# Neighbourhood-attention score evacuation in the overlapped images: PSUM copy on ScalarE, bias add on GpSimd, strip pipeline one slot longer

A Trainium2 kernel in raw Bass, reviewed for correctness before it was run.

## The reference

~~~python
import numpy as np
import jax
import jax.numpy as jnp
def _softmax(x, axis=-1):
    return jax.nn.softmax(x, axis=axis)
def _gelu(x):
    return jax.nn.gelu(x, approximate=True)
def _silu(x):
    return jax.nn.silu(x)
def _sigmoid(x):
    return jax.nn.sigmoid(x)
def _layernorm(x, axis=-1, eps=1e-05):
    m = jnp.mean(x, axis=axis, keepdims=True)
    v = jnp.var(x, axis=axis, keepdims=True)
    return (x - m) / jnp.sqrt(v + eps)
def _scatter_add(tgt, idx, src, axis=0):
    return tgt.at[idx].add(src)
def _segment_sum(src, seg, n):
    return jax.ops.segment_sum(src, seg, n)
kernel_name = 'mk_conv_attn_hybrid_d2_conv_nchw512_r4_bd6749'
def setup_inputs(seed: int=0):
    np.random.seed(seed)
    _w = jnp.asarray
    def _rec_inputs():
        import jax
        import jax.numpy as jnp
        _gk = jax.random.key(seed)
        x = -0.0003957 + 1 * jax.random.normal(jax.random.fold_in(_gk, 1), (8, 128, 56, 56), jnp.float32)
        return x
    x = _rec_inputs()
    def _L0_conv_setup():
        import jax, jax.numpy as jnp
        import numpy as np
        KSZ = 7
        HEADS = 16
        DIM = 128
        key = jax.random.key(seed)
        k0, k1, k2, k3 = jax.random.split(key, 4)
        B, C, H, W = (8, DIM, 56, 56)
        x = jax.random.normal(k0, (B, C, H, W), jnp.float32)
        qkv_w = jax.random.normal(k1, (3 * C, C), jnp.float32) * 0.02
        rpb = jax.random.normal(k2, (HEADS, 2 * KSZ - 1, 2 * KSZ - 1), jnp.float32) * 0.02
        proj_w = jax.random.normal(k3, (C, C), jnp.float32) * 0.02
        proj_b = jnp.zeros((C,), jnp.float32)
        return {'x': x, 'qkv_w': qkv_w, 'rpb': rpb, 'proj_w': proj_w, 'proj_b': proj_b}
    _L0_conv_all = _L0_conv_setup()
    _L0_conv_in = {k: v for k, v in _L0_conv_all.items() if k in ('qkv_w', 'rpb', 'proj_w', 'proj_b')}
    del _L0_conv_all
    def _L1_attn_setup():
        import jax, jax.numpy as jnp
        import numpy as np
        EMBED_DIM = 128
        NUM_HEADS = 8
        HEAD_DIM = EMBED_DIM // NUM_HEADS
        def _split_heads(x, B, S):
            return x.reshape(B, S, NUM_HEADS, HEAD_DIM).transpose(0, 2, 1, 3)
        key = jax.random.key(seed)
        ks = jax.random.split(key, 6)
        B, S, D = (2, 1024, EMBED_DIM)
        scale = 1.0 / np.sqrt(D)
        inputs = jax.random.normal(ks[0], (B, S, D), dtype=jnp.float32)
        Wq = jax.random.normal(ks[1], (D, D), dtype=jnp.float32) * scale
        Wk = jax.random.normal(ks[2], (D, D), dtype=jnp.float32) * scale
        Wv = jax.random.normal(ks[3], (D, D), dtype=jnp.float32) * scale
        Wo = jax.random.normal(ks[4], (D, D), dtype=jnp.float32) * scale
        zeros = jnp.zeros((D,), dtype=jnp.float32)
        return {'inputs': inputs, 'Wq': Wq, 'bq': zeros, 'Wk': Wk, 'bk': zeros, 'Wv': Wv, 'bv': zeros, 'Wo': Wo, 'bo': zeros}
    _L1_attn_all = _L1_attn_setup()
    _L1_attn_in = {k: v for k, v in _L1_attn_all.items() if k in ('Wq', 'bq', 'Wk', 'bk', 'Wv', 'bv', 'Wo', 'bo')}
    del _L1_attn_all
    def _L1_ffn_setup():
        import jax, jax.numpy as jnp
        import numpy as np
        BLOCK = 16
        NF4_TABLE = jnp.array([-1.0, -0.6961928009986877, -0.5250730514526367, -0.39491748809814453, -0.28444138169288635, -0.18477343022823334, -0.09105003625154495, 0.0, 0.07958029955625534, 0.16093020141124725, 0.24611230194568634, 0.33791524171829224, 0.44070982933044434, 0.5626170039176941, 0.7229568362236023, 1.0], dtype=jnp.float32)
        def _dequant_nf4(qidx, scales):
            w = NF4_TABLE[qidx].reshape(-1, BLOCK) * scales[:, None]
            return w.reshape(qidx.shape)
        key = jax.random.key(seed)
        k1, k2, k3, k4 = jax.random.split(key, 4)
        x = jax.random.normal(k1, (4, 2048, 128), dtype=jnp.float32)
        qidx = jax.random.randint(k2, (128, 128), 0, 16, dtype=jnp.int32)
        scales = jax.random.uniform(k3, (1024,), dtype=jnp.float32)
        W = jax.random.normal(k4, (128, 128), dtype=jnp.float32) * (1.0 / np.sqrt(512.0))
        return {'x': x, 'qidx': qidx, 'scales': scales, 'W': W}
    _L1_ffn_all = _L1_ffn_setup()
    _L1_ffn_in = {k: v for k, v in _L1_ffn_all.items() if k in ('qidx', 'scales', 'W')}
    del _L1_ffn_all
    return {'x': x, 'L0_conv_qkv_w': _L0_conv_in['qkv_w'], 'L0_conv_rpb': _L0_conv_in['rpb'], 'L0_conv_proj_w': _L0_conv_in['proj_w'], 'L0_conv_proj_b': _L0_conv_in['proj_b'], 'L1_attn_Wq': _L1_attn_in['Wq'], 'L1_attn_bq': _L1_attn_in['bq'], 'L1_attn_Wk': _L1_attn_in['Wk'], 'L1_attn_bk': _L1_attn_in['bk'], 'L1_attn_Wv': _L1_attn_in['Wv'], 'L1_attn_bv': _L1_attn_in['bv'], 'L1_attn_Wo': _L1_attn_in['Wo'], 'L1_attn_bo': _L1_attn_in['bo'], 'L1_ffn_qidx': _L1_ffn_in['qidx'], 'L1_ffn_scales': _L1_ffn_in['scales'], 'L1_ffn_W': _L1_ffn_in['W']}
def reference(x, L0_conv_qkv_w, L0_conv_rpb, L0_conv_proj_w, L0_conv_proj_b, L1_attn_Wq, L1_attn_bq, L1_attn_Wk, L1_attn_bk, L1_attn_Wv, L1_attn_bv, L1_attn_Wo, L1_attn_bo, L1_ffn_qidx, L1_ffn_scales, L1_ffn_W):
    import jax
    import jax.numpy as jnp
    def _L0_conv_ref(x, qkv_w, rpb, proj_w, proj_b):
        import jax, jax.numpy as jnp
        import numpy as np
        KSZ = 7
        HEADS = 16
        DIM = 128
        B, C, H, W = x.shape
        h, d = (HEADS, C // HEADS)
        scale = d ** (-0.5)
        r = KSZ // 2
        xf = x.transpose(0, 2, 3, 1)
        qkv = (xf @ qkv_w.T).reshape(B, H, W, 3, h, d).transpose(3, 0, 4, 1, 2, 5)
        q, k, v = (qkv[0] * scale, qkv[1], qkv[2])
        si = jnp.clip(jnp.arange(H) - r, 0, H - KSZ)
        sj = jnp.clip(jnp.arange(W) - r, 0, W - KSZ)
        ii = jnp.arange(H)
        jj = jnp.arange(W)
        logits = []
        for a in range(KSZ):
            ka = jnp.take(k, si + a, axis=2)
            bias_i = rpb[:, si + a - ii + (KSZ - 1)]
            for c in range(KSZ):
                kac = jnp.take(ka, sj + c, axis=3)
                bj = sj + c - jj + (KSZ - 1)
                l = jnp.einsum('bhijd,bhijd->bhij', q, kac) + bias_i[:, :, bj][None]
                logits.append(l)
        logits = jnp.stack(logits, axis=-1)
        attn = jax.nn.softmax(logits, axis=-1)
        out = jnp.zeros_like(q)
        t = 0
        for a in range(KSZ):
            va = jnp.take(v, si + a, axis=2)
            for c in range(KSZ):
                vac = jnp.take(va, sj + c, axis=3)
                out = out + attn[..., t, None] * vac
                t += 1
        out = out.transpose(0, 2, 3, 1, 4).reshape(B, H, W, C)
        y = out @ proj_w.T + proj_b
        return y.transpose(0, 3, 1, 2)
    def _L1_attn_ref(inputs, Wq, bq, Wk, bk, Wv, bv, Wo, bo):
        import jax, jax.numpy as jnp
        import numpy as np
        EMBED_DIM = 128
        NUM_HEADS = 8
        HEAD_DIM = EMBED_DIM // NUM_HEADS
        def _split_heads(x, B, S):
            return x.reshape(B, S, NUM_HEADS, HEAD_DIM).transpose(0, 2, 1, 3)
        B, S, D = inputs.shape
        q = _split_heads(inputs @ Wq + bq, B, S)
        k = _split_heads(inputs @ Wk + bk, B, S)
        v = _split_heads(inputs @ Wv + bv, B, S)
        scale = 1.0 / jnp.sqrt(jnp.asarray(HEAD_DIM, dtype=inputs.dtype))
        scores = jnp.einsum('bhqd,bhkd->bhqk', q, k) * scale
        weights = jax.nn.softmax(scores, axis=-1)
        attn = jnp.einsum('bhqk,bhkd->bhqd', weights, v)
        attn = attn.transpose(0, 2, 1, 3).reshape(B, S, D)
        return attn @ Wo + bo
    def _L1_ffn_ref(x, qidx, scales, W):
        import jax, jax.numpy as jnp
        import numpy as np
        BLOCK = 16
        NF4_TABLE = jnp.array([-1.0, -0.6961928009986877, -0.5250730514526367, -0.39491748809814453, -0.28444138169288635, -0.18477343022823334, -0.09105003625154495, 0.0, 0.07958029955625534, 0.16093020141124725, 0.24611230194568634, 0.33791524171829224, 0.44070982933044434, 0.5626170039176941, 0.7229568362236023, 1.0], dtype=jnp.float32)
        def _dequant_nf4(qidx, scales):
            w = NF4_TABLE[qidx].reshape(-1, BLOCK) * scales[:, None]
            return w.reshape(qidx.shape)
        w_lora = _dequant_nf4(qidx, scales)
        y = jnp.einsum('bsd,od->bso', x, w_lora)
        out = jnp.einsum('bsd,od->bso', y, W)
        return out
    def _gn(v, G=32, eps=1e-05):
        B_, C_, H_, W_ = v.shape
        g = v.reshape(B_, G, C_ // G, H_, W_)
        m = jnp.mean(g, axis=(2, 3, 4), keepdims=True)
        s = jnp.var(g, axis=(2, 3, 4), keepdims=True)
        return ((g - m) / jnp.sqrt(s + eps)).reshape(v.shape)
    def _ln_c(v, eps=1e-06):
        m = jnp.mean(v, axis=1, keepdims=True)
        s = jnp.var(v, axis=1, keepdims=True)
        return (v - m) / jnp.sqrt(s + eps)
    def _ln_t(v, eps=1e-05):
        m = jnp.mean(v, axis=-1, keepdims=True)
        s = jnp.var(v, axis=-1, keepdims=True)
        return (v - m) / jnp.sqrt(s + eps)
    def _to_tokens(v):
        B_, C_, H_, W_ = v.shape
        return v.reshape(B_, C_, H_ * W_).transpose(0, 2, 1)
    def _from_tokens(t, like):
        B_, C_, H_, W_ = like.shape
        return t.transpose(0, 2, 1).reshape(B_, C_, H_, W_)
    x = x + _L0_conv_ref(_gn(x), L0_conv_qkv_w, L0_conv_rpb, L0_conv_proj_w, L0_conv_proj_b)
    t = _to_tokens(x)
    t = t + _L1_attn_ref(_ln_t(t), L1_attn_Wq, L1_attn_bq, L1_attn_Wk, L1_attn_bk, L1_attn_Wv, L1_attn_bv, L1_attn_Wo, L1_attn_bo)
    t = t + _L1_ffn_ref(_ln_t(t), L1_ffn_qidx, L1_ffn_scales, L1_ffn_W)
    x = _from_tokens(t, x)
    return x
_drawn_inputs = setup_inputs
def setup_inputs(seed=0):
    import zlib
    import numpy as np
    out = dict(_drawn_inputs(seed))
    spreads = {'L0_conv_proj_b': (0.0, 0.1),
     'L1_attn_bq': (0.0, 0.671),
     'L1_attn_bk': (0.0, 0.8),
     'L1_attn_bv': (0.0, 0.1),
     'L1_attn_bo': (0.0, 0.1)}
    factors = {'L0_conv_qkv_w': 7.764, 'L0_conv_rpb': 8.0, 'L0_conv_proj_w': 7.777}
    for name, (base, spread) in spreads.items():
        noise = np.random.default_rng([zlib.crc32(name.encode()), seed]).standard_normal(out[name].shape)
        drawn = base * np.exp(spread * noise) if base else spread * noise
        out[name] = jnp.asarray(drawn.astype(out[name].dtype))
    for name, factor in factors.items():
        out[name] = (out[name] * factor).astype(out[name].dtype)
    return out
~~~

## The kernel before

This version passed the check below.

Parts that the change does not touch are left out, as marked.

~~~python
import collections
from contextlib import ExitStack
import numpy as np
import concourse.bass as bass
from concourse import mybir
F32 = mybir.dt.float32
BF16 = mybir.dt.bfloat16
I32 = mybir.dt.int32
ALU = mybir.AluOpType
ACT = mybir.ActivationFunctionType
AX = mybir.AxisListType
P = 128
SIDE = 56
TOK = SIDE * SIDE
BLK = 448
NBLK = TOK // BLK
KSZ = 7
NHEADS = 16
NDIM = P // NHEADS
QI, QJ = 2, 4
WI, WJ = QI + KSZ - 1, QJ + KSZ - 1
KEYS = WI * WJ
UNITS = SIDE // QJ
STRIPS = SIDE // QI
PADJ = KSZ // 2
WIDE = SIDE + 2 * PADJ
VROW = SIDE * 2
MASKED = -1.0e30
ROW_TYPES = [0, 1, 2, 3, 4, 5, STRIPS - 2, STRIPS - 1]
KPAD = 96
AHEADS = 8
ADIM = P // AHEADS
GH = 4
GROUPS = AHEADS // GH
CHUNKS = -(-TOK // P)
LAST = TOK - (CHUNKS - 1) * P
Q_PARTS = [0, 1, 2, 0, 1, 0]
K_PARTS = [0, 0, 0, 1, 1, 2]
ROWS = len(Q_PARTS) * ADIM
ROWSM = ROWS + 3
AUNITS = GROUPS * NBLK
ST_BANKS, MAX_BANK, MAX_BANKS, SUM_BANK, SIDE_BANK = 3, 3, 3, 6, 7
QT = 32
QTILES = GH * BLK // P
KBLK = 512
WHOLE = TOK // KBLK
REST = TOK - WHOLE * KBLK
PACK = KBLK // REST
MAXES = QTILES * WHOLE + -(-QTILES // PACK)
MAX_CHUNKS = 21
# ... lines 51 to 53 left out
FIRST_STEPS = max_steps(0).start
# ... lines 55 to 62 left out
VE = ADIM + 1
VCOLS = GH * VE
Q_SLOTS = [0, 1, 2, 0, 1, 2, 0, 1, 2, 3, 0, 1, 2, 3]
PERIOD, FIRST_STRIP = 9, 39
PIECES = [(0, 5), (5, 10), (10, UNITS)]
BLOCK_STRIPS = STRIPS // NBLK
BLOCK_ROWS = BLK // SIDE
SIDE_READER = {"gn_mean": "dve", "gn_var": "act", "k1": "dve", "v1": "act", "q1": "act", "scores": "dve",
# ... lines 71 to 73 left out
class Plan:
# ... lines 75 to 119 left out
    def fix(self, t, sub, task, i):
        if task in SIDE_READER:
            assert (t, sub) not in self.taken, (t, sub, task, self.taken[t, sub])
            self.taken[t, sub] = (task, i)
        self.at[t, sub].append((task, i))
# ... lines 125 to 127 left out
            t, sub = t + sub, 1 - sub
        self.fix(t, sub, task, i)
        return t
    def front(self):
        for j in range(NBLK - 1):
            self.fix(8 + j, 0, "stats", j)
        self.fix(20, 0, "stats", NBLK - 1)
        self.fix(21, 0, "gn_sums", 0)
        for s in range(STRIPS):
            t = FIRST_STRIP + PERIOD * s
            for n in range(3):
                self.fix(t + n, 0, "scores", 3 * s + n)
            self.fix(t + 3, 0, "maxima", s)
            self.fix(t + 4, 0, "subtract", s)
            self.fix(t + 5, 1, "exponentials", s)
            self.fix(t + 6, 0, "halve_sum", s)
            self.fix(t + 7, 0, "sum_up", s)
            self.fix(t + 2 * PERIOD - 1, 1, "gather", s)
            self.fix(t + 8, 0, "invert_strip", s)
            self.fix(t + 8, 1, "normalise", s)
            for c in range(4):
                self.fix(t + PERIOD + 3 + c, 0, "turn", 4 * s + c)
            self.fix(t + 2 * PERIOD - 1, 0, "values", s)
            self.fix(t - 5, 1, "roll_keys", s)
            self.fix(t - 4, 0, "spread_queries", s)
            self.fix(t + (PERIOD if s else 0), 0, "load_windows", s)
        self.place(22, "gn_mean", 0)
        self.place(23, "gn_var", 0)
        for j in range(NBLK):
            self.fix(24 + j, 1, "norm", j)
            t = self.place(25 + j, "v1", j)
            self.fix(t + 1, 1, "store_v1", j)
# ... lines 160 to 262 left out
def window_row(strip):
    return min(max(QI * strip - KSZ // 2, 0), SIDE - WI)
def row_type(strip):
    return strip if strip < 2 else 2 + (strip - 2) % 4 if strip < STRIPS - 2 else strip - STRIPS + len(ROW_TYPES)
def ring_runs(rows):
# ... lines 268 to 296 left out
def hybrid_block(nc, images, x, consts, qkv_wT, rpb, proj_wT, proj_b, Wq, bq, Wk, bk, Wv, bv, Wo, bo,
                 qidx, scales, WT, out):
    vT_dram = nc.dram_tensor("vT_padded", (SIDE * WIDE, P), F32, kind="Internal").ap()
    q_dram = nc.dram_tensor("q_dram", (images, 3, P, TOK), BF16, kind="Internal").ap()
    k_dram = nc.dram_tensor("k_dram", (images, 3, P, TOK), BF16, kind="Internal").ap()
    v_dram = nc.dram_tensor("v_dram", (images, GROUPS, P, CHUNKS, VCOLS), F32, kind="Internal").ap()
    xv = x.rearrange("b c y x -> b c (y x)")
    yv = out.rearrange("b c y x -> b c (y x)")
    with ExitStack() as ctx:
        def sb(name, shape, dt=F32):
            return ctx.enter_context(nc.sbuf_tensor(name, shape, dt))
        def sem(name):
            return ctx.enter_context(nc.semaphore(name))
        C = sb("C", [P, consts.shape[1]])
# ... lines 311 to 323 left out
        X = sb("X", [P, TOK])
        KP = sb("KP", [P, GROUPS, GH, TOK], BF16)
        QP = sb("QP", [P, max(Q_SLOTS) + 1, GH * BLK], BF16)
        VA = sb("VA", [P, GROUPS, CHUNKS * VCOLS + 32])
        PB = [sb(f"PB{n}", [P, GH, BLK]) for n in range(2)]
# ... lines 329 to 337 left out
        XN = sb("XN", [P, 2, BLK])
        Kn = sb("Kn", [P, 2, BLK])
        KR = sb("KR", [P, WI, WIDE])
        Qn = sb("Qn", [P, 2, BLK])
        QB = sb("QB", [P, UNITS, P])
        SC = sb("SC", [P, 2, UNITS, KEYS])
        VTs = SC[:, 1, :, :].rearrange("p u k -> p (u k)")[:, 0:4 * P].rearrange("p (c e) -> p c e", c=4)
        HS = sb("HS", [P, UNITS, KEYS // 2])
        NM = sb("NM", [P, 16])
        SUMS = sb("SUMS", [P, 2, 16])
        PT = sb("PT", [P, UNITS, P])
        VP = sb("VP", [P, UNITS, P])
        PVM = sb("PVM", [P, GH, UNITS, QI * QJ])
        On = sb("On", [P, 2, BLK])
        XL, SQ, SD = sb("XL", [P, BLK]), sb("SQ", [P, BLK]), sb("SD", [P, BLK])
        k_full, q_full, rest = sb("k_full", [P, BLK]), sb("q_full", [P, BLK]), sb("rest", [P, BLK])
        k_parts, q_parts = sb("k_parts", [P, 3, BLK], BF16), sb("q_parts", [P, 3, BLK], BF16)
        VS = sb("VS", [P, 4, GROUPS * GH, VE])
# ... lines 356 to 360 left out
        strip_buffers = [SC[:, n, :, :] for n in range(2)] + [
            PB[n].rearrange("p h t -> p (h t)")[:, 0:UNITS * KEYS].rearrange("p (u k) -> p u k", u=UNITS) for n in range(2)]
        lower_row, upper_row = (C[:, n:n + 1] for n in (consts.shape[1] - 2, consts.shape[1] - 1))
        PS = ctx.enter_context(nc.psum_tensor("PS", [P, 8, 512], F32))
        early_in, weights_in = sem("early_in"), sem("weights_in")
        paced = sem("paced")
        table_filled, table_cols_in = sem("table_filled"), sem("table_cols_in")
        table_half, table_complete = sem("table_half"), sem("table_complete")
        vpad_out = sem("vpad_out")
        setup_dve, setup_chain, setup_pool, setup_pe = (
            sem("setup_dve"), sem("setup_chain"), sem("setup_pool"), sem("setup_pe"))
        x_in, stats_in, gn_cols, gn_in, gn_mean_read, gn_chain = (
            sem("x_in"), sem("stats_in"), sem("gn_cols"), sem("gn_in"), sem("gn_mean_read"), sem("gn_chain"))
        gn_log, gn_rstd, xn_in = sem("gn_log"), sem("gn_rstd"), sem("xn_in")
        k1_in, k1_read, v1_in, v1_read, vT_out = (
            sem("k1_in"), sem("k1_read"), sem("v1_in"), sem("v1_read"), sem("vT_out"))
        q1_in, q1_read, queries_in = sem("q1_in"), sem("q1_read"), sem("queries_in")
        keys_rolled = sem("keys_rolled")
        scores_in, biased, max_in, shifted, exps = (
            sem("scores_in"), sem("biased"), sem("max_in"), sem("shifted"), sem("exps"))
        sum_halved, paired = sem("sum_halved"), sem("paired")
        summed, inverted, normalised = sem("summed"), sem("inverted"), sem("normalised")
        turned, turned_read = sem("turned"), sem("turned_read")
        windows_in = [sem("windows_in0"), sem("windows_in1")]
        pv_in, masked, out_strip = sem("pv_in"), sem("masked"), sem("out_strip")
        proj_in, x2_in, mean2_in, centred2, squared2 = (
            sem("proj_in"), sem("x2_in"), sem("mean2_in"), sem("centred2"), sem("squared2"))
        var2_in, log2, rstd2, normed2 = sem("var2_in"), sem("log2"), sem("rstd2"), sem("normed2")
        k2_in, k2_read, k_split, k_out = sem("k2_in"), sem("k2_read"), sem("k_split"), sem("k_out")
        q2_in, q2_read, q_split, q_out = sem("q2_in"), sem("q2_read"), sem("q_split"), sem("q_out")
        v2_in, v2_read, v_out = sem("v2_in"), sem("v2_read"), sem("v_out")
# ... lines 392 to 405 left out
        def wait(eng, s, value):
            if not isinstance(value, int) or value > 0:
                eng.wait_ge(s, value)
        def apart(eng):
            eng.sem_inc(paced, 1)
        def of(b, ahead, per, at):
# ... lines 412 to 420 left out
        def tokens(unit):
            i = unit % AUNITS % NBLK
            return slice(i * BLK, (i + 1) * BLK)
        def strip_buffer(s, ahead):
            return strip_buffers[s % 2] if ahead else strip_buffers[s % 4]
        def exp_buffer(k, c):
# ... lines 427 to 430 left out
        def side_read(b, ahead, task, i):
            if task == "gn_mean":
                return gn_mean_read, of(b, ahead, 1, 1)
            if task == "gn_var":
                return gn_log, of(b, ahead, 1, 1)
            if task == "k1":
                return k1_read, of(b, ahead, NBLK, i + 1)
            if task == "v1":
                return v1_read, of(b, ahead, NBLK, i + 1)
            if task == "q1":
                return q1_read, of(b, ahead, NBLK, i + 1)
            if task == "scores":
                return biased, of(b, ahead, 3 * STRIPS, i + 1)
            if task == "turn":
                return turned_read, of(b, ahead, 4 * STRIPS, i + 1)
            if task == "values":
                return masked, of(b, ahead, STRIPS, i + 1)
            if task == "proj":
                return x2_in, of(b, ahead, NBLK, i + 1)
            if task == "mean2":
                return centred2, of(b, ahead, NBLK, i + 1)
            if task == "var2":
                return log2, of(b, ahead, NBLK, i + 1)
            if task == "k2":
                return k2_read, of(b, ahead, NBLK, i + 1)
# ... lines 456 to 477 left out
        ALONE_SLOTS = max(t for t, sub in alone.at) + 1
# ... lines 479 to 489 left out
        def _(sp):
# ... lines 491 to 534 left out
            def side(b, ahead):
                def store_v1(j):
# ... lines 537 to 540 left out
                    for r in range(2):
                        dst = bass.AP(tensor=vT_dram.tensor, offset=((BLOCK_ROWS * j + r) * WIDE + PADJ) * P,
                                      ap=[[P, SIDE], [2 * WIDE * P, 4], [1, P]])
                        sp.dma_start(dst, VTs[SIDE * r:SIDE * (r + 1), :, :]).then_inc(vT_out, 16)
                def load_windows(s):
                    rows = new_rows(s)
# ... lines 547 to 674 left out
        def _(pool):
            G = nc.gpsimd
# ... lines 677 to 687 left out
            def side(b, ahead):
                def roll_keys(s):
                    rows = new_rows(s)
                    if len(rows):
                        pool.wait_ge(k1_read, of(b, ahead, NBLK, rows[-1] // BLOCK_ROWS + 1))
                    wait(pool, scores_in, of(b, ahead, 3 * STRIPS, 3 * s))
                    apart(pool)
                    k_img = Kn.rearrange("p o (y x) -> p (o y) x", x=SIDE)
# ... lines 696 to 702 left out
                def spread_queries(s):
                    pool.wait_ge(q1_read, of(b, ahead, NBLK, s // BLOCK_STRIPS + 1))
                    wait(pool, scores_in, of(b, ahead, 3 * STRIPS, 3 * s))
                    apart(pool)
                    if ahead == 0:
# ... lines 708 to 716 left out
                    for i in range(QI):
                        at = (s % BLOCK_STRIPS * QI + i) * SIDE
                        dst = QB.rearrange("p u (h i j) -> p u h i j", h=NHEADS, i=QI)[:, :, :, i, :]
                        src = Qn[:, s // BLOCK_STRIPS % 2, at:at + SIDE].rearrange("p (u o j) -> p u o j", o=1, j=QJ) \
                            .to_broadcast([P, UNITS, NHEADS, QJ])
                        m = own_head.rearrange("p (o h a) -> p o h a", o=1, a=1).to_broadcast([P, UNITS, NHEADS, QJ])
                        ins = G.tensor_tensor(dst, src, m, ALU.mult)
                    ins.then_inc(queries_in, 1)
                def halve_sum(s):
                    pool.wait_ge(exps, of(b, ahead, STRIPS, s + 1))
                    wait(pool, summed, of(b, ahead, STRIPS, s))
                    apart(pool)
                    G.tensor_tensor(HS[:, :, :], SC[:, s % 2, :, 0:KEYS // 2], SC[:, s % 2, :, KEYS // 2:KEYS],
                                    ALU.add).then_inc(sum_halved, 1)
                def gather(s):
                    j, at = s // BLOCK_STRIPS, s % BLOCK_STRIPS * (QI * SIDE)
                    pool.wait_ge(masked, of(b, ahead, STRIPS, s + 1))
                    if s % BLOCK_STRIPS == 0:
                        wait(pool, proj_in, of(b, ahead, NBLK, j - 1))
                        apart(pool)
                    G.tensor_tensor(PVM[:, 0:2, :, :], PVM[:, 0:2, :, :], PVM[:, 2:4, :, :], ALU.add).then_inc(paired, 1)
                    pool.wait_ge(paired, of(b, ahead, STRIPS, s + 1))
                    v = PVM.rearrange("p h u (i j) -> p h i u j", i=QI)
                    o = On[:, j % 2, at:at + QI * SIDE].rearrange("p (i u j) -> p i u j", i=QI, u=UNITS)
                    G.tensor_tensor(o, v[:, 0, :, :, :], v[:, 1, :, :, :], ALU.add).then_inc(out_strip, 1)
                def subtract(s):
                    pool.wait_ge(max_in, of(b, ahead, STRIPS, s + 1))
                    m = NM[:, 0:UNITS].rearrange("p (u o) -> p u o", o=1).to_broadcast([P, UNITS, KEYS])
                    sc = strip_buffer(s, ahead)
                    G.tensor_tensor(sc, sc, m, ALU.add).then_inc(shifted, 1)
                def normalise(s):
                    pool.wait_ge(inverted, of(b, ahead, STRIPS, s + 1))
                    r = SUMS[:, 1, 0:UNITS].rearrange("p (u o) -> p u o", o=1).to_broadcast([P, UNITS, KEYS])
                    sc = strip_buffer(s, ahead)
                    G.tensor_tensor(sc, sc, r, ALU.mult).then_inc(normalised, 1)
                def split(full, parts, read, split_, stored, other, j):
                    pool.wait_ge(read, of(b, ahead, NBLK, j + 1))
                    apart(pool)
                    wait(pool, stored, of(b, ahead, 16 * NBLK, 16 * j))
                    apart(pool)
                    G.tensor_copy(parts[:, 0, :], full[:, :]).then_inc(split_, 1)
                    pool.wait_ge(split_, of(b, ahead, 4 * NBLK, 4 * j + 1))
                    apart(pool)
                    G.tensor_tensor(rest[:, :], full[:, :], parts[:, 0, :], ALU.subtract).then_inc(split_, 1)
                    pool.wait_ge(split_, of(b, ahead, 4 * NBLK, 4 * j + 2))
                    apart(pool)
                    G.tensor_copy(parts[:, 1, :], rest[:, :]).then_inc(split_, 1)
                    pool.wait_ge(split_, of(b, ahead, 4 * NBLK, 4 * j + 3))
                    apart(pool)
                    G.tensor_tensor(parts[:, 2, :], rest[:, :], parts[:, 1, :], ALU.subtract).then_inc(split_, 1)
                def split_max(k):
                    pool.wait_ge(shift_negated, of(b, 0, AUNITS, k + 1))
                    apart(pool)
                    G.tensor_copy(shift_parts[:, 0, :], shift[:, 0, :]).then_inc(shift_split, 1)
                    pool.wait_ge(shift_split, of(b, 0, AUNITS * 3, k * 3 + 1))
                    G.tensor_tensor(shift[:, 1, :], shift[:, 0, :], shift_parts[:, 0, :],
                                    ALU.subtract).then_inc(shift_chain, 1)
                    pool.wait_ge(shift_chain, of(b, 0, AUNITS, k + 1))
                    apart(pool)
                    G.tensor_copy(shift_parts[:, 1, :], shift[:, 1, :]).then_inc(shift_split, 1)
                    pool.wait_ge(shift_split, of(b, 0, AUNITS * 3, k * 3 + 2))
                    G.tensor_tensor(shift_parts[:, 2, :], shift[:, 1, :], shift_parts[:, 1, :],
                                    ALU.subtract).then_inc(shift_split, 1)
                def normalise_unit(k):
                    pool.wait_ge(sums_inverse, of(b, 0, AUNITS, k))
                    wait(pool, ffn_in, thirds_before(b, k))
                    G.tensor_tensor(normed[:, :], tail[:, 0, :], tail[:, 1, :], ALU.mult).then_inc(attn_normed, 1)
                def do(task, i):
                    if task == "roll_keys":
                        roll_keys(i)
                    elif task == "spread_queries":
                        spread_queries(i)
                    elif task == "halve_sum":
                        halve_sum(i)
                    elif task == "gather":
                        gather(i)
                    elif task == "subtract":
                        subtract(i)
                    elif task == "normalise":
                        normalise(i)
                    elif task == "split_k":
                        split(k_full, k_parts, k2_read, k_split, k_out, q_split, i)
                    elif task == "split_q":
                        split(q_full, q_parts, q2_read, q_split, q_out, k_split, i)
                    elif task == "split_max":
                        split_max(i)
                    elif task == "normalise_unit":
                        normalise_unit(i)
                return do
# ... lines 806 to 819 left out
        def _(pe):
# ... lines 821 to 827 left out
            def side(b, ahead):
# ... lines 829 to 854 left out
                def q1(j, bank):
                    pe.wait_ge(xn_in, of(b, ahead, 2 * NBLK, NBLK + j + 1))
                    across(bank, W_qkv[:, 0:P], XN[:, (NBLK + j) % 2, :]).then_inc(q1_in, 1)
                def scores(s, p, bank):
                    pe.wait_ge(queries_in, of(b, ahead, STRIPS, s + 1))
                    pe.wait_ge(keys_rolled, of(b, ahead, STRIPS, s + 1))
                    apart(pe)
                    u0, u1 = PIECES[p]
                    if ahead == 0:
                        for u in range(u0, u1):
                            for g in range(4):
                                r = slice(32 * g, 32 * g + 32)
                                ins = mm(PS[r, bank, (u - u0) * KEYS:(u - u0 + 1) * KEYS], QB[r, u, 0:32],
                                         KR[r, :, u * QJ:u * QJ + WJ], start=True, stop=True,
                                         tile_position=(32 * g, 32 * g))
                        ins.then_inc(scores_in, 1)
                        return
                    for u in range(u0, u1):
                        for g in range(4):
                            r = slice(32 * g, 32 * g + 32)
                            ins = mm(PS[r, bank, (u - u0) * KEYS:(u - u0 + 1) * KEYS], QB[:, u, r],
                                     KR[:, :, u * QJ:u * QJ + WJ], start=True, stop=True, tile_position=(0, 32 * g))
                    ins.then_inc(scores_in, 1)
                def turn(s, c, bank):
                    pe.wait_ge(normalised, of(b, ahead, STRIPS, s + 1))
                    apart(pe)
                    for u in range(4 * c, min(4 * c + 4, UNITS)):
                        ins = nc.tensor.transpose(PS[0:KEYS, bank, (u % 4) * P:(u % 4 + 1) * P],
                                                  strip_buffer(s, ahead)[:, u, :], ident)
                    ins.then_inc(turned, 1)
                def values(s, bank):
                    pe.wait_ge(turned_read, of(b, ahead, 4 * STRIPS, 4 * s + 4))
# ... lines 887 to 1017 left out
            def image(b, kind):
# ... lines 1019 to 1063 left out
                for k in range(AUNITS):
                    for c in range(CHUNKS):
                        later = k + (1 if c < MAX_CHUNKS else 2)
                        steps = list(max_steps(c)) if later < AUNITS or kind != "last" else []
                        def maxima(n):
                            for m in steps[:n]:
                                score_for_max(b, later, m)
# ... lines 1071 to 1088 left out
        def _(act):
# ... lines 1090 to 1092 left out
            S = nc.scalar
            def side(b, ahead):
                def gn_var(bank):
                    act.wait_ge(gn_in, of(b, ahead, 2, 2))
                    apart(act)
                    S.activation(gn[:, 7:8], PS[:, bank, 0:1], ACT.Ln, bias=eps5).then_inc(gn_log, 1)
                    act.wait_ge(gn_log, of(b, ahead, 1, 1))
                    S.activation(gn[:, 8:9], gn[:, 7:8], ACT.Exp, scale=-0.5).then_inc(gn_rstd, 1)
                def v1(j, bank):
                    act.wait_ge(v1_in, of(b, ahead, NBLK, j + 1))
                    wait(act, vT_out, of(b, ahead, 32 * NBLK, 32 * j))
                    if j == 0:
                        wait(act, turned, of(b, ahead, 4 * STRIPS, 0))
                    apart(act)
                    S.activation(VTs[0:VROW, :, :].rearrange("p c e -> p (c e)"), PS[0:VROW, bank, :],
                                 ACT.Copy).then_inc(v1_read, 1)
                def q1(j, bank):
                    act.wait_ge(q1_in, of(b, ahead, NBLK, j + 1))
                    wait(act, queries_in, of(b, ahead, STRIPS, BLOCK_STRIPS * (j - 1)))
                    apart(act)
                    S.activation(Qn[:, j % 2, :], PS[:, bank, 0:BLK], ACT.Copy,
                                 scale=float(NDIM) ** -0.5).then_inc(q1_read, 1)
                def exponentials(s):
                    act.wait_ge(shifted, of(b, ahead, STRIPS, s + 1))
                    v = strip_buffer(s, ahead).rearrange("p u k -> p (u k)")
                    S.activation(v, v, ACT.Exp).then_inc(exps, 1)
                def turn(s, c, bank):
                    act.wait_ge(turned, of(b, ahead, 4 * STRIPS, 4 * s + c + 1))
                    wait(act, pv_in, of(b, ahead, STRIPS, s))
                    u0, u1 = 4 * c, min(4 * c + 4, UNITS)
                    S.activation(PT[0:KEYS, u0:u1, :].rearrange("p u e -> p (u e)"), PS[0:KEYS, bank, 0:(u1 - u0) * P],
                                 ACT.Copy).then_inc(turned_read, 1)
                def values(s, bank):
                    act.wait_ge(pv_in, of(b, ahead, STRIPS, s + 1))
                    wait(act, out_strip, of(b, ahead, STRIPS, s))
                    apart(act)
                    pv = PS[:, bank, 0:BLK].rearrange("p (u h q) -> p h u q", u=UNITS, h=GH)
                    for h in range(GH):
                        ins = S.activation(PVM[:, h, :, :], pv[:, h, :, :], ACT.Copy, scale=head_mask[:, h:h + 1])
                    ins.then_inc(masked, 1)
                def square2(j):
# ... lines 1134 to 1154 left out
                def negate_max(k):
                    act.wait_ge(max_turned, of(b, 0, AUNITS, k + 1))
                    wait(act, shift_in, of(b, 0, AUNITS * 48, k * 48))
                    S.activation(shift[:, 0, :], PS[0:QTILES, SIDE_BANK, 0:P], ACT.Copy,
                                 scale=-1.0).then_inc(shift_negated, 1)
                def invert(k):
# ... lines 1161 to 1168 left out
                def var3(i):
                    act.wait_ge(var3_in, of(b, third(i), NBLK, i + 1))
                    S.activation(tail[:, 1, :], PS[:, SIDE_BANK, 0:BLK], ACT.Ln, bias=eps5).then_inc(log3, 1)
                    act.wait_ge(log3, of(b, third(i), NBLK, i + 1))
                    S.activation(tail[:, 1, :], tail[:, 1, :], ACT.Exp, scale=-0.5).then_inc(rstd3, 1)
                def do(task, i, bank):
                    if task == "gn_var":
                        gn_var(bank)
                    elif task == "v1":
                        v1(i, bank)
                    elif task == "q1":
                        q1(i, bank)
                    elif task == "exponentials":
                        exponentials(i)
                    elif task == "turn":
                        turn(i // 4, i % 4, bank)
                    elif task == "values":
                        values(i, bank)
                    elif task == "square2":
                        square2(i)
                    elif task == "var2":
                        var2(i, bank)
                    elif task == "k2":
                        k2(i, bank)
                    elif task == "q2":
# ... lines 1194 to 1209 left out
            def image(b, kind):
# ... lines 1211 to 1215 left out
                def read_sums(k):
                    act.wait_ge(pv_done, of(b, 0, AUNITS * CHUNKS, (k + 1) * CHUNKS))
                    wait(act, x_updated, of(b, 0, AUNITS, k))
                    S.activation(tail[:, 0, :], PS[:, SUM_BANK, 0:BLK], ACT.Copy).then_inc(attn_read, 1)
                if kind == "after":
                    read_sums(-1)
# ... lines 1222 to 1242 left out
        def _(dve):
            V = nc.vector
# ... lines 1245 to 1250 left out
            def side(b, ahead):
                def fill_table(r):
# ... lines 1253 to 1262 left out
                    for slot, n, (y0, y1) in runs:
                        out = nat_bias[:, r, :, slot * WJ:(slot + n) * WJ]
                        V.scalar_tensor_tensor(out=out, in0=stage1[:, :, y0:y0 + n, :].rearrange("p t r k -> p t (r k)"),
                                               scalar=lower_row, in1=out, op0=ALU.mult, op1=ALU.add).then_inc(table_complete, 1)
                def close_table():
                    dve.wait_ge(table_complete, sum(len(table_runs(r)) for r in range(len(ROW_TYPES))))
                    dve.wait_ge(vpad_out, 32)
                def dequant(i):
# ... lines 1271 to 1282 left out
                    else:
                        V.tensor_tensor(w, w, term, ALU.add).then_inc(setup_dve, 1)
                    dve.wait_ge(setup_dve, i + 2)
                def combine(bank):
                    dve.wait_ge(setup_pe, 1)
                    V.tensor_copy(W_ffn[:, :], PS[:, bank, 0:P]).then_inc(setup_dve, 1)
                def first_max(i, bank):
                    k, m = i
                    dve.wait_ge(max_scores, alone.maxima.index(i) + 1)
                    reduce_tile(k, m, bank)
                def stats_of(j):
                    dve.wait_ge(x_in, of(b, ahead, 32, 16 if ahead and j < NBLK - 1 else 32))
                    V.bn_stats(stats[:, j, :], blk(X2, j)).then_inc(stats_in, 1)
                def gn_sums():
# ... lines 1297 to 1299 left out
                def gn_mean(bank):
                    dve.wait_ge(gn_in, of(b, ahead, 2, 1))
                    V.tensor_copy(gn[:, 4:5], PS[:, bank, 0:1]).then_inc(gn_mean_read, 1)
                    dve.wait_ge(gn_mean_read, of(b, ahead, 1, 1))
                    V.tensor_tensor(gn[:, 5:6], gn[:, 0:1], gn[:, 4:5], ALU.subtract).then_inc(gn_chain, 1)
                    dve.wait_ge(gn_chain, of(b, ahead, 2, 1))
                    V.tensor_tensor(gn[:, 6:7], gn[:, 5:6], gn[:, 5:6], ALU.mult).then_inc(gn_chain, 1)
                    dve.wait_ge(gn_chain, of(b, ahead, 2, 2))
                    V.tensor_tensor(gn[:, 3:4], gn[:, 6:7], gn[:, 1:2], ALU.add).then_inc(gn_cols, 1)
                def norm(n):
                    j = n % NBLK
# ... lines 1311 to 1313 left out
                    if n >= NBLK + 2:
                        dve.wait_ge(q1_in, of(b, ahead, NBLK, n - 1 - NBLK))
                    if n < 2:
                        wait(dve, q1_in, of(b, ahead, NBLK, 0))
                    apart(dve)
                    V.tensor_scalar(XN[:, n % 2, :], blk(X2, j), gn[:, 4:5], gn[:, 8:9], ALU.subtract,
                                    ALU.mult).then_inc(xn_in, 1)
                def k1(j, bank):
                    dve.wait_ge(k1_in, of(b, ahead, NBLK, j + 1))
                    wait(dve, keys_rolled, of(b, ahead, STRIPS, max(4 * j - 5, 0)))
                    V.tensor_copy(Kn[:, j % 2, :], PS[:, bank, 0:BLK]).then_inc(k1_read, 1)
                def scores(s, p, bank):
                    dve.wait_ge(scores_in, of(b, ahead, 3 * STRIPS, 3 * s + p + 1))
                    wait(dve, turned, of(b, ahead, 4 * STRIPS, 4 * (s - (1 if ahead else 3))))
                    if s == 1 and p == 0:
                        dve.wait_ge(vT_out, of(b, ahead, 32 * NBLK, 32 * NBLK))
                    u0 = PIECES[p][0]
                    for v0, v1_, kind in (((0, 1, 0), (1, 5, 1)), ((5, 10, 1),), ((10, 13, 1), (13, 14, 2)))[p]:
                        m = v1_ - v0
                        ins = V.tensor_tensor(
                            strip_buffer(s, ahead)[:, v0:v1_, :],
                            PS[:, bank, (v0 - u0) * KEYS:(v1_ - u0) * KEYS].rearrange("p (u k) -> p u k", u=m),
                            nat_bias[:, row_type(s), kind:kind + 1, :].to_broadcast([P, m, KEYS]), ALU.add)
                    ins.then_inc(biased, 1)
                def maxima(s):
                    dve.wait_ge(biased, of(b, ahead, 3 * STRIPS, 3 * s + 3))
                    wait(dve, shifted, of(b, ahead, STRIPS, s))
                    V.tensor_reduce(NM[:, 0:UNITS], strip_buffer(s, ahead), AX.X, ALU.max, negate=True).then_inc(max_in, 1)
                def sum_up(s):
                    if ahead == 0:
                        dve.wait_ge(exps, s + 1)
                        wait(dve, inverted, s)
                        V.tensor_reduce(SUMS[:, 0, 0:UNITS], strip_buffer(s, 0), AX.X, ALU.add).then_inc(summed, 1)
                        return
                    dve.wait_ge(sum_halved, of(b, 0, STRIPS, s + 1))
                    V.tensor_reduce(SUMS[:, 0, 0:UNITS], HS[:, :, :], AX.X, ALU.add).then_inc(summed, 1)
                def invert_strip(s):
                    dve.wait_ge(summed, of(b, ahead, STRIPS, s + 1))
                    wait(dve, normalised, of(b, ahead, STRIPS, s))
                    V.reciprocal(SUMS[:, 1, 0:UNITS], SUMS[:, 0, 0:UNITS]).then_inc(inverted, 1)
                def proj(j, bank):
                    if ahead == 0 and j == 0:
                        dve.wait_ge(weights_in, 16 * 20)
                        dve.wait_ge(setup_pool, 1)
                    dve.wait_ge(proj_in, of(b, ahead, NBLK, j + 1))
                    V.scalar_tensor_tensor(out=blk(X2, j), in0=PS[:, bank, 0:BLK], scalar=bias_cols[:, 0:1],
                                           in1=blk(X2, j), op0=ALU.add, op1=ALU.add).then_inc(x2_in, 1)
                def mean2(j, bank):
                    dve.wait_ge(mean2_in, of(b, ahead, NBLK, j + 1))
                    wait(dve, v2_in, of(b, ahead, NBLK, j))
                    V.tensor_tensor(XL[:, :], blk(X2, j), PS[:, bank, 0:BLK], ALU.subtract).then_inc(centred2, 1)
                def scale2(j):
                    dve.wait_ge(rstd2, of(b, ahead, NBLK, j + 1))
# ... lines 1367 to 1379 left out
                def project(k):
# ... lines 1381 to 1383 left out
                    if unit < NBLK:
                        dve.wait_ge(x_moved, of(b, 0, 32, 16 if unit < NBLK - 1 else 32))
                        apart(dve)
                        ins = V.scalar_tensor_tensor(out=xb, in0=PS[:, SIDE_BANK, 0:BLK], scalar=bias_cols[:, 3:4],
                                                     in1=xb, op0=ALU.add, op1=ALU.add)
                    else:
                        ins = V.tensor_tensor(xb, xb, PS[:, SIDE_BANK, 0:BLK], ALU.add)
                    ins.then_inc(x_updated, 1)
                def mean3(i):
                    dve.wait_ge(mean3_in, of(b, third(i), NBLK, i + 1))
                    V.tensor_tensor(normed[:, :], blk(X, i), PS[:, SIDE_BANK, 0:BLK], ALU.subtract).then_inc(centred3, 1)
                def scale3(i):
                    dve.wait_ge(rstd3, of(b, third(i), NBLK, i + 1))
                    V.tensor_tensor(normed[:, :], normed[:, :], tail[:, 1, :], ALU.mult).then_inc(normed3, 1)
                def ffn(i):
                    dve.wait_ge(ffn_in, of(b, third(i), NBLK, i + 1))
                    V.tensor_tensor(blk(X, i), blk(X, i), PS[:, SIDE_BANK, 0:BLK], ALU.add).then_inc(ffn_out, 1)
                def do(task, i, bank):
                    if task == "stats":
                        stats_of(i)
                    elif task == "gn_sums":
                        gn_sums()
                    elif task == "gn_mean":
                        gn_mean(bank)
                    elif task == "norm":
                        norm(i)
                    elif task == "k1":
                        k1(i, bank)
                    elif task == "scores":
                        scores(i // 3, i % 3, bank)
                    elif task == "maxima":
                        maxima(i)
                    elif task == "sum_up":
                        sum_up(i)
                    elif task == "invert_strip":
                        invert_strip(i)
                    elif task == "proj":
                        proj(i, bank)
                    elif task == "mean2":
                        mean2(i, bank)
                    elif task == "scale2":
                        scale2(i)
# ... lines 1426 to 1492 left out
def kernel(x, L0_conv_qkv_w, L0_conv_rpb, L0_conv_proj_w, L0_conv_proj_b, L1_attn_Wq, L1_attn_bq, L1_attn_Wk,
# ... lines 1494 to 1504 left out
    for name, a in args.items():
        a = np.ascontiguousarray(a)
        arrays[f"in_{name}"] = a
        aps[name] = nc.dram_tensor(f"in_{name}", a.shape, mybir.dt.from_np(a.dtype), kind="ExternalInput").ap()
    aps["out"] = nc.dram_tensor("out_y", arrays["in_x"].shape, F32, kind="ExternalOutput").ap()
# ... lines 1510 to 1513 left out
~~~

## The change

While an image's convolution stage runs ahead beside the previous image's attention, VectorE no longer evacuates the neighbourhood scores. ScalarE copies each PSUM piece into the strip buffer, and a new GpSimd task, `add_bias`, adds the relative-position bias and mask for the whole strip in two instructions. The later steps of a strip, from `maxima` to `normalise`, move one slot later to make room. The first image, which runs alone, keeps its fused VectorE evacuation.

~~~diff
--- before.py
+++ after.py
@@ -136,16 +136,17 @@
         for s in range(STRIPS):
             t = FIRST_STRIP + PERIOD * s
             for n in range(3):
                 self.fix(t + n, 0, "scores", 3 * s + n)
-            self.fix(t + 3, 0, "maxima", s)
-            self.fix(t + 4, 0, "subtract", s)
-            self.fix(t + 5, 1, "exponentials", s)
-            self.fix(t + 6, 0, "halve_sum", s)
-            self.fix(t + 7, 0, "sum_up", s)
+            self.fix(t + 3, 0, "add_bias", s)
+            self.fix(t + 4, 0, "maxima", s)
+            self.fix(t + 5, 0, "subtract", s)
+            self.fix(t + 6, 1, "exponentials", s)
+            self.fix(t + 7, 0, "halve_sum", s)
+            self.fix(t + 8, 0, "sum_up", s)
             self.fix(t + 2 * PERIOD - 1, 1, "gather", s)
-            self.fix(t + 8, 0, "invert_strip", s)
-            self.fix(t + 8, 1, "normalise", s)
+            self.fix(t + 9, 0, "invert_strip", s)
+            self.fix(t + 9, 1, "normalise", s)
             for c in range(4):
                 self.fix(t + PERIOD + 3 + c, 0, "turn", 4 * s + c)
             self.fix(t + 2 * PERIOD - 1, 0, "values", s)
             self.fix(t - 5, 1, "roll_keys", s)
@@ -375,8 +376,9 @@
         k1_in, k1_read, v1_in, v1_read, vT_out = (
             sem("k1_in"), sem("k1_read"), sem("v1_in"), sem("v1_read"), sem("vT_out"))
         q1_in, q1_read, queries_in = sem("q1_in"), sem("q1_read"), sem("queries_in")
         keys_rolled = sem("keys_rolled")
+        scores_copied, strip_biased = sem("scores_copied"), sem("strip_biased")
         scores_in, biased, max_in, shifted, exps = (
             sem("scores_in"), sem("biased"), sem("max_in"), sem("shifted"), sem("exps"))
         sum_halved, paired = sem("sum_halved"), sem("paired")
         summed, inverted, normalised = sem("summed"), sem("inverted"), sem("normalised")
@@ -439,9 +441,9 @@
                 return v1_read, of(b, ahead, NBLK, i + 1)
             if task == "q1":
                 return q1_read, of(b, ahead, NBLK, i + 1)
             if task == "scores":
-                return biased, of(b, ahead, 3 * STRIPS, i + 1)
+                return (scores_copied, of(b, 0, 3 * STRIPS, i + 1)) if ahead else (biased, i + 1)
             if task == "turn":
                 return turned_read, of(b, ahead, 4 * STRIPS, i + 1)
             if task == "values":
                 return masked, of(b, ahead, STRIPS, i + 1)
@@ -738,8 +740,17 @@
                     pool.wait_ge(paired, of(b, ahead, STRIPS, s + 1))
                     v = PVM.rearrange("p h u (i j) -> p h i u j", i=QI)
                     o = On[:, j % 2, at:at + QI * SIDE].rearrange("p (i u j) -> p i u j", i=QI, u=UNITS)
                     G.tensor_tensor(o, v[:, 0, :, :, :], v[:, 1, :, :, :], ALU.add).then_inc(out_strip, 1)
+                def add_bias(s):
+                    pool.wait_ge(scores_copied, of(b, 0, 3 * STRIPS, 3 * s + 3))
+                    apart(pool)
+                    sc, kinds = strip_buffer(s, ahead), nat_bias[:, row_type(s), :, :]
+                    ends = sc[:, 0:UNITS:UNITS - 1, :]
+                    G.tensor_tensor(ends, ends, kinds[:, 0:3:2, :], ALU.add)
+                    inner = sc[:, 1:UNITS - 1, :]
+                    G.tensor_tensor(inner, inner, kinds[:, 1:2, :].to_broadcast([P, UNITS - 2, KEYS]),
+                                    ALU.add).then_inc(strip_biased, 1)
                 def subtract(s):
                     pool.wait_ge(max_in, of(b, ahead, STRIPS, s + 1))
                     m = NM[:, 0:UNITS].rearrange("p (u o) -> p u o", o=1).to_broadcast([P, UNITS, KEYS])
                     sc = strip_buffer(s, ahead)
@@ -789,8 +800,10 @@
                     elif task == "halve_sum":
                         halve_sum(i)
                     elif task == "gather":
                         gather(i)
+                    elif task == "add_bias":
+                        add_bias(i)
                     elif task == "subtract":
                         subtract(i)
                     elif task == "normalise":
                         normalise(i)
@@ -1111,8 +1124,17 @@
                     wait(act, queries_in, of(b, ahead, STRIPS, BLOCK_STRIPS * (j - 1)))
                     apart(act)
                     S.activation(Qn[:, j % 2, :], PS[:, bank, 0:BLK], ACT.Copy,
                                  scale=float(NDIM) ** -0.5).then_inc(q1_read, 1)
+                def scores(s, p, bank):
+                    act.wait_ge(scores_in, of(b, ahead, 3 * STRIPS, 3 * s + p + 1))
+                    wait(act, turned, of(b, ahead, 4 * STRIPS, 4 * (s - 1)))
+                    if s == 1 and p == 0:
+                        act.wait_ge(vT_out, of(b, ahead, 32 * NBLK, 32 * NBLK))
+                    apart(act)
+                    u0, u1 = PIECES[p]
+                    S.activation(strip_buffer(s, ahead)[:, u0:u1, :].rearrange("p u k -> p (u k)"),
+                                 PS[:, bank, 0:(u1 - u0) * KEYS], ACT.Copy).then_inc(scores_copied, 1)
                 def exponentials(s):
                     act.wait_ge(shifted, of(b, ahead, STRIPS, s + 1))
                     v = strip_buffer(s, ahead).rearrange("p u k -> p (u k)")
                     S.activation(v, v, ACT.Exp).then_inc(exps, 1)
@@ -1177,8 +1199,11 @@
                     elif task == "v1":
                         v1(i, bank)
                     elif task == "q1":
                         q1(i, bank)
+                    elif task == "scores":
+                        if ahead:
+                            scores(i // 3, i % 3, bank)
                     elif task == "exponentials":
                         exponentials(i)
                     elif task == "turn":
                         turn(i // 4, i % 4, bank)
@@ -1322,12 +1347,12 @@
                     dve.wait_ge(k1_in, of(b, ahead, NBLK, j + 1))
                     wait(dve, keys_rolled, of(b, ahead, STRIPS, max(4 * j - 5, 0)))
                     V.tensor_copy(Kn[:, j % 2, :], PS[:, bank, 0:BLK]).then_inc(k1_read, 1)
                 def scores(s, p, bank):
-                    dve.wait_ge(scores_in, of(b, ahead, 3 * STRIPS, 3 * s + p + 1))
-                    wait(dve, turned, of(b, ahead, 4 * STRIPS, 4 * (s - (1 if ahead else 3))))
+                    dve.wait_ge(scores_in, 3 * s + p + 1)
+                    wait(dve, turned, 4 * (s - 3))
                     if s == 1 and p == 0:
-                        dve.wait_ge(vT_out, of(b, ahead, 32 * NBLK, 32 * NBLK))
+                        dve.wait_ge(vT_out, 32 * NBLK)
                     u0 = PIECES[p][0]
                     for v0, v1_, kind in (((0, 1, 0), (1, 5, 1)), ((5, 10, 1),), ((10, 13, 1), (13, 14, 2)))[p]:
                         m = v1_ - v0
                         ins = V.tensor_tensor(
@@ -1335,9 +1360,12 @@
                             PS[:, bank, (v0 - u0) * KEYS:(v1_ - u0) * KEYS].rearrange("p (u k) -> p u k", u=m),
                             nat_bias[:, row_type(s), kind:kind + 1, :].to_broadcast([P, m, KEYS]), ALU.add)
                     ins.then_inc(biased, 1)
                 def maxima(s):
-                    dve.wait_ge(biased, of(b, ahead, 3 * STRIPS, 3 * s + 3))
+                    if ahead:
+                        dve.wait_ge(strip_biased, of(b, 0, STRIPS, s + 1))
+                    else:
+                        dve.wait_ge(biased, 3 * s + 3)
                     wait(dve, shifted, of(b, ahead, STRIPS, s))
                     V.tensor_reduce(NM[:, 0:UNITS], strip_buffer(s, ahead), AX.X, ALU.max, negate=True).then_inc(max_in, 1)
                 def sum_up(s):
                     if ahead == 0:
@@ -1409,9 +1437,10 @@
                         norm(i)
                     elif task == "k1":
                         k1(i, bank)
                     elif task == "scores":
-                        scores(i // 3, i % 3, bank)
+                        if not ahead:
+                            scores(i // 3, i % 3, bank)
                     elif task == "maxima":
                         maxima(i)
                     elif task == "sum_up":
                         sum_up(i)
~~~

## The check

The check is the build for the chip, then a run in the instruction-level simulator with its race detector on. The run must end, and the outputs must be finite and agree with the reference within bounds. The ways it can end:

A. it passes
B. a data race: two accesses to the same memory (SBUF, PSUM or DRAM) that nothing orders, a PSUM bank conflict among them
C. a semaphore race: a wait that different increments can meet, or an increment or clear that is not ordered with a wait and can change what the wait sees
D. deadlock or hang: instructions wait on each other for ever, whether the build finds the cycle, the simulator stops, or the run times out
E. NaN or inf turns up in an output or on the way
F. wrong values: finite, but they differ from the reference by more than the check allows
G. a read of memory that was never written or still holds another tile's data, or an access out of bounds
H. the build refuses the kernel: no space, an operand or instruction that the hardware rules do not allow, or a check of the builder such as low-precision accumulation
I. the chip stops the program with an error

## The review, before the run

**Does `add_bias` run in the alone image?** ScalarE guards its new task with `if ahead:`, but GpSimd calls `add_bias(i)` with no guard. If the alone plan contained the task, GpSimd would wait for ever on `scores_copied`. The existing `halve_sum` is also unguarded, and VectorE waits for it with `of(b, 0, STRIPS, s + 1)`. That count is right only if `halve_sum` never runs in the alone image. So `front()` appears to serve the ahead plan alone, and `add_bias` is scheduled only there. The alone plan's code is not shown, so this is inferred.

**Semaphore counts.**
- `scores_copied` gets three increments per strip, from ScalarE only and only when ahead. The waits are `of(b, 0, 3 * STRIPS, 3 * s + 3)` on GpSimd and `i + 1` in `side_read`. At b=0 they start from 1, and each image adds 84.
- `strip_biased` gets one per strip from GpSimd, and `maxima` waits for `s + 1` on the same base.
- `biased` now counts only image 0, and its waits are the literals `3 * s + 3` and `i + 1`.
- No semaphore gains a second incrementing engine; `paced`, which no shown code waits on, already had several.

**Slot order, with strip s at t.** The sequence is:
- scores at t to t+2, add_bias at t+3, maxima at t+4, subtract at t+5
- exponentials at (t+6,1), halve_sum at t+7, sum_up at t+8
- invert at (t+9,0), normalise at (t+9,1), turn from t+12

Every wait points to an earlier slot, or to an earlier engine in the same slot. `invert_strip` needs the previous `normalise`, which is at (t,1). `halve_sum` needs the previous `sum_up`, at t-1. GpSimd at (t+5,0) has subtract(s) listed before spread_queries(s+1). The tasks that occupy the side bank keep their slots, so the `taken` assertion is not affected.

**New blocking on ScalarE.** `scores` for s=1 waits for all of `vT_out`, and ScalarE itself produces the `v1` data behind it. That would deadlock if `v1(6)` came after slot 48. It is placed from slot 31, so it should come well before. The `turned` wait of `4 * (s - 1)` needs strip s-2, whose turns are at t-6 to t-3. Reading side slots at sub 0 on ScalarE has a precedent in `turn` and `values`.

**Strip buffer reuse.** The ahead image has two buffers. ScalarE overwrites one after `turned` covers strip s-2. PE's turn waited for `normalised`, which follows the exponentials, the subtraction and the maximum, so all earlier accesses are ordered. The VTs alias lies in SC[:,1] and is covered by the `vT_out` wait before piece 0; pieces 1 and 2 follow it in ScalarE order.

**Two GpSimd instructions, one increment.** `ends` and `inner` write disjoint units, and only `inner` signals. `spread_queries` already does the same on GpSimd with `ins.then_inc(queries_in, 1)` after two instructions. The next GpSimd access, `subtract`, goes through `max_in`.

**Reads of `nat_bias` by GpSimd.** VectorE fills the table and waits on `table_complete`. GpSimd waited on `max_in` throughout image 0, so it is ordered after those writes.

**PSUM.** ScalarE reads 320 or 400 columns of one bank. PE's next write waits on `scores_copied` through `side_read`. GpSimd touches SBUF only.

**Indices and numerics.** `0:UNITS:UNITS - 1` selects units 0 and 13, and `0:3:2` selects kinds 0 and 2. Units 1 to 12 take kind 1, exactly as in the VectorE code. The arithmetic is still an fp32 add, and a -1e30 mask stays finite. The stepped slices do not divide evenly (14 by 13, 3 by 2), which a strict slicer might refuse.

**Least trust.** The hidden dispatch deserves least trust. `SIDE_READER` still says `"scores": "dve"`; if its values chose the engine in ahead slots, no engine would read the scores. The `if ahead` and `if not ahead` guards suggest that every engine sees every task.

Chances: A 79%, B 4%, C 1%, D 8%, E 1%, F 2%, G 1%, H 4%, I 0%.

Forecast: A.

## The result

The version passed the check. It also gave the right result on a Trainium2 chip.

## Which parts matter

Each of these was run through the same check:

- the change without its part at lines 1181 to 1329 (from `elif task == "exponentials":`) of the kernel before: deadlocked ("DeadlockException: Deadlock detected! / simulate(): machine quiescent with 18 timeline(s) still parked — deadlock: /   core 0 I-13565: parked on SemWait { wait: SyncWait { sync_type: semaphore, id: 130, ant_name: Some("scores_copied"), wait_mode: sem_ge_imm, wait_value: Some(1), wait_reg: None }, receive_overhead_ns: 12 }")
- the change without its part at lines 1339 to 1413 (from `dve.wait_ge(biased, of(b, ahead, 3 * STRIPS, 3 * s + 3))`) of the kernel before: failed with a data race ("PsumBankConflict: PSUM bank conflict (core 0): DVE READ(PS) and the earlier PE WRITE(PS) both use PSUM bank 7, partitions 0-31, and nothing orders them: the earlier instruction is PE instruction #5901 and engine DVE is only synchronized with PE instructions through #5888. Two engines may not access one 2048-byte PSUM bank within the same 32-partition quadrant at the same time, reads included and whether or not their bytes overlap (here partitions 0-31 on PE and 0-127 on DVE): the bank is one single-ported RAM per partition and the hardware does not arbit")

## Why

The change splits one VectorE task into a ScalarE copy and a GpSimd add, for the ahead images only. It holds because dispatch, semaphore choice and wait counts all switch on `ahead` together. The two runs with a part left out show what happens when they do not.

**Who fills `scores_copied`.** Only ScalarE's `scores` increments it, and only `if ahead: scores(i // 3, i % 3, bank)` calls that function. One run left out the part holding this call and kept VectorE's `if not ahead` guard. No engine then evacuated an ahead piece. The run ended with a core parked on `scores_copied` with `wait_value: Some(1)`.

In code order, the increment sits at the first ahead piece. A wait for 1 comes from `side_read` for `i = 0`, which gates the next use of the bank. `add_bias` would first ask for 3. This is a missing increment, not a cycle. The value 1 also shows that `of(b, 0, 3 * STRIPS, i + 1)` starts from zero in the first ahead image. The message does not name the parked engine.

**VectorE's literal waits.** VectorE's `scores` now waits for `3 * s + p + 1` and `4 * (s - 3)`, with no image base. Those numbers are right for image 0 only. In a later image they are already met, so they order nothing.

The guard `if not ahead:` keeps VectorE away. The run without that part, which also restored the old wait in `maxima`, let VectorE read PSUM bank 7, the `SIDE_BANK`, with nothing ordering the read after PE instruction #5901. VectorE was synchronised with PE only through #5888. It also shows that VectorE does meet the `"scores"` task in ahead slots.

**PSUM bank.** ScalarE waits for `scores_in` at `of(b, ahead, 3 * STRIPS, 3 * s + p + 1)` before it reads. The bank is released through `side_read` on `scores_copied`, the semaphore that ScalarE's copy raises. Leaving `side_read` on `biased` would name a semaphore that nothing raises in ahead images (not run).

**Strip buffers.** An ahead image uses `strip_buffers[s % 2]`. ScalarE's wait for `turned` at `4 * (s - 1)` requires all four turns of strip s-2, the previous user. The alone distance of three strips would not ask for those turns; ScalarE's own `turn` tasks for strip s-2, at slots t-6 to t-3, wait for the same counts of `turned` and would then carry that order (not run). `VTs` lies in the second buffer, and the `vT_out` wait at strip 1, piece 0 covers it.

**The add.** GpSimd waits for `3 * s + 3`, that is, all three pieces. `ends` covers units 0 and 13 with kinds 0 and 2. `inner` covers units 1 to 12 with kind 1. Only `inner` raises `strip_biased`, and `maxima` waits for `s + 1` of it. The race detector accepted this, and the builder accepted the stepped slices.

**Slots.** `normalise` moves to slot t+9 and the first `turn` stays at t+12, so the longer chain still fits. `subtract(s)` and `spread_queries(s+1)` now share slot t+5 on GpSimd. `subtract(s)` is appended first.

**Not settled.** The alone plan and the per-slot loops are left out. The clean end shows that GpSimd does not reach `add_bias` in the alone image, because nothing there would raise `scores_copied`. Neither run separates its removed lines from each other.

## On a chip

This version gave the right result on a Trainium2 chip, so nothing stays open for that case, though one correct run does not cover every timing. The single increment after two GpSimd instructions rests on a skill page: the GPSIMD Engine Reference of the Trainium skill says that each core starts the next instruction as soon as it finishes its own share of the last, and that an instruction completes when all eight cores are done.

## The review in hindsight

The forecast was right. The deciding steps were the count of `scores_copied` (three per strip, from ScalarE only, against `3 * s + 3` and `i + 1`) and the slot check that every wait points backwards.

It put the least trust in the dispatch and reasoned that the paired guards suggest "every engine sees every task". Both runs with a part left out failed exactly there, one without ScalarE's call and one without VectorE's guard.

One gap is real. The review noted literal waits on `biased`, but not that VectorE's `scores_in` and `turned` waits also lost their image base. With those literals and no `if not ahead:`, nothing orders VectorE's PSUM read after PE's write, as the second run shows; with image bases the read would still be unordered with ScalarE's copy and with PE's next write, which waits on `scores_copied` (not run). The diff printed both lines.

## What to carry to other kernels

When a task moves to another engine in one mode only, check four things as a set: the new engine's call, the old engine's guard, the semaphore that releases the buffer, and the counts on both sides. A missing call leaves the new semaphore at zero, and a wait on it never ends, as in the first run. A wait reduced to first-image literals, on a semaphore that each image adds to, is safe only while a guard keeps that code out of later images or something else carries the order there; without either, the old value is already met, and the read races the PSUM write it should wait for.
